# A change to a kernel

A Trainium2 kernel in raw Bass. Each change is traced through the code before it is run; then its result is given, and at the end why.

## The inputs

From the reference program:

~~~python
kernel_name = 'mk_cond_resid_d2_seqx_r8_3fe478'
~~~

The reference program's inputs, by name, type and shape:

~~~text
x: float32 [8, 128, 128]
itok_B_0_8: int32 [8]
itok_B_0_2: int32 [8]
L0_cond_W1: float32 [10, 128, 32]
L0_cond_b1: float32 [10, 32]
L0_cond_W2: float32 [10, 32, 128]
L0_cond_b2: float32 [10, 128]
L0_cond_gamma: float32 [10, 128]
L0_cond_beta: float32 [10, 128]
L1_cond_expert_wi: float32 [4, 128, 512]
L1_cond_expert_wo: float32 [4, 512, 128]
L1_cond_share_wi: float32 [3, 128, 512]
L1_cond_share_wo: float32 [3, 512, 128]
L1_cond_gate_vecs: float32 [3, 4]
L1_cond_gate_w1: float32 [512, 128]
L1_cond_gate_w2: float32 [128, 4]
~~~

## The kernel

This version passes the check below. Parts that the changes do not touch are left out, as marked.

~~~python
from contextlib import ExitStack
import concourse.bass as bass
from concourse import mybir
def conditional_residual_mlps(
    nc: bass.Bass,
    x: bass.AP,
    language: bass.AP,
    kind: bass.AP,
    W1: bass.AP,
    b1: bass.AP,
    W2: bass.AP,
    b2: bass.AP,
    gamma: bass.AP,
    beta: bass.AP,
    expert_wi: bass.AP,
    expert_wo: bass.AP,
    share_wi: bass.AP,
    share_wo: bass.AP,
    gate_vecs: bass.AP,
    gate_w1: bass.AP,
    gate_w2: bass.AP,
    out: bass.AP,
):
# ... lines 24 to 26 left out
    ALU = mybir.AluOpType
    ACT = mybir.ActivationFunctionType
    AX = mybir.AxisListType
    B, S, D = x.shape
    L, _, A = W1.shape
    E, _, F = expert_wi.shape
    SH = share_wi.shape[0]
    T = gate_vecs.shape[0]
    G = SH + 1
    P = 128
    HB = P // A
    NH = B // HB
    HT = HB * S
    FC = F // P
    M = SH + E
    EPS = 1e-5
    assert S == P and D == P and HT == 512 and E == T + 1 and NH == 2 and FC == 4
    ALL, PARTS = None, (0, 1)
    SIZES = (2, 3, 4)
    SLOT_OF = [(par, i) for par in range(2) for i in range(len(SIZES))]
    SLOTS = len(SLOT_OF)
    RUNS = ([("shared", 0, m, ALL) for m in range(SH - 1)]
# ... lines 49 to 51 left out
    SETS, RING = SH + SLOTS, 4
    BUFS = SH + RING
    NQ, NK = 2 * len(SIZES), B + 1
    STEPS = {0: {3: 3, 4: 3, 5: -3, 6: 3}, 1: {0: 1, 2: 1, 3: -2, 4: 4, 5: 1, 6: -2, 7: 1}, 2: {0: 4, 4: -4},
             3: {1: -2, 3: 2, 5: -2, 6: 2, 8: -2}, 4: {3: -2, 4: 2, 6: -2}, 5: {4: -2}}
    UNITS = [(r, c) for r in range(len(RUNS)) for c in range(FC)]
    FIRST_SLOT, END_SLOT = SH - 1, SH - 1 + SLOTS
    LAST = len(RUNS) - 1
    GATE_RUN = LAST - SH
    WARM = 8
    NBUF = 3
    AHEAD = NBUF - 1
    PAIR = 2
    PAIRS = B // PAIR
    GATES = [END_SLOT * FC + 6, (GATE_RUN + 1) * FC + 1]
    BY_POOL = (0, 1)
    MIXTURE_AT = [[(4 + i, i % G, 2 + i // G) for i in range(2 * G)],
                  [(4, 0, HB), (5, 0, HB + 1), (6, 1, HB), (7, 1, HB + 1), (9, 2, HB), (10, 2, HB + 1)]]
    E_AT = {(FIRST_SLOT + 3) * FC + 2 + b: [b] for b in range(B)}
    O_AT = {END_SLOT * FC + 2: [0, 1], END_SLOT * FC + 3: [2, 3], END_SLOT * FC + 4: [4]}
    O_AT.update({END_SLOT * FC + b: [b] for b in range(HB + 1, B)})
    SET_ORDER = [0, 1] + list(range(SH, SETS)) + [2]
    HIGH_AT = {2: [(3, 0)], 3: [(3, 1)], 6: [(4, 0)], 7: [(4, 1)], 9: [(5, 0)], 10: [(5, 1)]}
    for n, w in enumerate(SET_ORDER[5:]):
        HIGH_AT.update({(n + 3) * FC: [(w, 0)], (n + 3) * FC + 2: [(w, 1)]})
    RESULTS = {10: 0, 12: 1}
    ctx = ExitStack()
    with ctx:
        def sb(name, shape, dt=f32):
            return ctx.enter_context(nc.sbuf_tensor(name, shape, dt))
        def sem(name):
            return ctx.enter_context(nc.semaphore(name))
        x_in = sb("x_in", [P, B, D])
# ... lines 85 to 87 left out
        W1s = sb("W1s", [P, B, A])
# ... lines 89 to 91 left out
        gv = sb("gv", [P, T, E])
        gw1 = sb("gw1", [P, G, D])
        gw2 = sb("gw2", [P, G])
        w_raw = sb("w_raw", [P, 2, BUFS, F])
        ident = sb("ident", [P, P])
# ... lines 97 to 104 left out
        xT = sb("xT", [P, B * S])
        ha = sb("ha", [P, PAIRS, S])
# ... lines 107 to 116 left out
        wh = sb("wh", [P, 2, SETS, F], f32r)
        wl = sb("wl", [P, 2, SETS, F], f32r)
# ... lines 119 to 124 left out
        kind_f = sb("kind_f", [P, B])
        seq_no = sb("seq_no", [P, NK])
        key = sb("key", [P, B])
        sq = sb("sq", [P, B, B])
# ... lines 129 to 133 left out
        N_TAB = B + 2 * NQ
        tab = sb("tab", [P, N_TAB])
        tab_i = sb("tab_i", [P, N_TAB], i32)
# ... lines 137 to 151 left out
        bank = [ctx.enter_context(nc.psum_tensor(f"bank{n}", [P, 512], f32)) for n in range(8)]
        h_ps = bank[0:NBUF]
        b1_ps = bank[1]
        cols_ps = bank[0]
        acc = bank[3:5]
        xt_ps = [bank[5], bank[3]]
        w1_ps = bank[6]
        y_ps = [bank[7], bank[4], bank[5], bank[7]]
        zt_ps = [bank[1:3], [bank[6], bank[5]]]
        gh_ps = bank[6]
# ... lines 162 to 164 left out
        s_lang, s_kind, s_b1in, s_par, s_gv, s_gate = (
            sem(n) for n in ("s_lang", "s_kind", "s_b1in", "s_par", "s_gv", "s_gate"))
        s_x = [sem(f"s_x_half{h}") for h in range(NH)]
        s_w1 = sem("s_w1")
        s_w1c = [sem(f"s_w1c_half{h}") for h in range(NH)]
        s_w2 = [sem(f"s_w2_pair{n}") for n in range(PAIRS)]
        s_wi = [sem(f"s_wi{w}") for w in range(SETS)]
# ... lines 172 to 184 left out
        s_xt = sem("s_xt")
        s_xtc = [sem(f"s_xtc_half{h}") for h in range(NH)]
        s_eps = sem("s_eps")
        s_dev = sem("s_dev")
        s_h0 = sem("s_h0")
# ... lines 190 to 202 left out
        s_wh = [sem(f"s_wh{w}") for w in range(SETS)]
        s_wl = [sem(f"s_wl{w}") for w in range(SETS)]
# ... lines 205 to 212 left out
        s_types = sem("s_types")
        s_steps = sem("s_steps")
        s_tab = sem("s_tab")
        s_wseq = sem("s_wseq")
        s_xs = sem("s_xs")
        s_back = sem("s_back")
        s_ec_even = sem("s_ec_even")
# ... lines 220 to 233 left out
        def half(h):
            return slice(h * HB, (h + 1) * HB)
        def cols(h):
            return slice(h * HT, (h + 1) * HT)
        def seq(b):
            return slice(b * S, (b + 1) * S)
        def pair(n):
            return slice(n * PAIR * S, (n + 1) * PAIR * S)
        def on_all(row):
            return row.rearrange("(a b) -> a b", a=1).to_broadcast([P, B])
        def set_of(r):
            return RUNS[r][2] if RUNS[r][0] == "shared" else r - FIRST_SLOT + SH
        def buf(w):
            return w if w < SH else SH + (w - SH) % RING
        def place(k, what):
            return B + SLOTS * what + k
        def size(k):
            return SIZES[SLOT_OF[k][1]]
        def tokens(row, part):
            if part is ALL:
                return row
            n = S // len(PARTS)
            return row.rearrange("p (s t) -> p s t", t=S)[:, :, part * n:(part + 1) * n]
        def packed(row, r):
            run = RUNS[r]
            if run[0] == "shared":
                return row if run[3] is ALL else row[:, 0:HT // len(PARTS)].rearrange("p (s t) -> p s t", s=HB)
            return row[:, 0:size(run[1]) * S].rearrange("p (s t) -> p s t", t=S)
        def acc_of(r):
            if RUNS[r][0] != "shared":
                return packed(acc[r % 2][:, :], r)
            _, h, m, part = RUNS[r]
            return tokens((last_acc if part is not ALL and m == SH - 1 else acc[r % 2])[:, :], part)
        results = list(RESULTS.values()) + list(range(len(RESULTS), PAIRS))
        block = ctx.enter_context(nc.Block())
        def loaded(engine, name, row, tops):
            regs = [engine.alloc_register(f"{name}{n}") for n in range(len(tops))]
            engine.reg_load(regs, row)
            return [engine.snap(reg, min_val=0, max_val=top) for reg, top in zip(regs, tops)]
        def load_starts(engine):
            engine.wait_ge(s_tab, 1)
            return loaded(engine, "start", tab_i[0:1, place(0, 0):place(SLOTS, 0)], [B - size(k) for k in range(SLOTS)])
        def load_adapters(engine, langs, h):
            engine.wait_ge(s_zero, 1)
            for b in range(h * HB, (h + 1) * HB):
                n, i = divmod(b, PAIR)
                engine.dma_start(W2z[A * i:A * i + A, n, i, :],
                                 W2[bass.ds(langs[b], 1), :, :].rearrange("l a d -> (l a) d")).then_inc(s_w2[n], 16)
        def load_wi(engine, w, src):
            if w >= SH + RING:
                engine.wait_ge(s_wl[w - RING], 2)
            engine.dma_start(w_raw[:, 0, buf(w), :], src).then_inc(s_wi[w], 16)
        def load_wo(engine, w, src):
            engine.dma_start(w_raw[:, 1, buf(w), :].rearrange("p (c d) -> p c d", d=D),
                             src.rearrange("(c p) d -> p c d", p=P)).then_inc(s_wo[w], 16)
        @block.sync
        def _(sp):
# ... lines 291 to 293 left out
            sp.dma_start(kind_p[:, :], on_all(kind)).then_inc(s_kind, 16)
            sp.dma_start(x_in[:, half(1), :], x[half(1), :, :].rearrange("b s d -> s b d")).then_inc(s_x[1], 16)
            def load_slot(k):
                e = experts[k]
                load_wi(sp, SH + k, expert_wi[bass.ds(e, 1), :, :].rearrange("e d f -> (e d) f"))
                load_wo(sp, SH + k, expert_wo[bass.ds(e, 1), :, :].rearrange("e f d -> (e f) d"))
            sp.wait_ge(s_lang, 16)
            langs = loaded(sp, "lang", lang_p[0:1, :], [L - 1] * B)
            load_adapters(sp, langs, 0)
            load_wi(sp, 0, share_wi[0, :, :])
            load_wo(sp, 0, share_wo[0, :, :])
            load_adapters(sp, langs, 1)
            load_wi(sp, 1, share_wi[1, :, :])
            load_wo(sp, 1, share_wo[1, :, :])
            sp.wait_ge(s_tab, 1)
            experts = loaded(sp, "expert", tab_i[0:1, place(0, 1):place(SLOTS, 1)], [E - 1] * SLOTS)
            for k in range(RING):
                load_slot(k)
            ranks = loaded(sp, "rank", tab_i[0:1, 0:B], [B - 1] * B)
            def placed(b):
                return xs[:, :, :, :].bitcast(f32)[:, bass.ds(ranks[b], 1), :, :]
            def given(b):
                return x1hl[:, b:b + 1, :, :].bitcast(f32)
            sp.wait_ge(s_x1h, PAIRS // 2)
            sp.wait_ge(s_x1l, PAIRS // 2)
            for b in range(HB):
                sp.dma_start(placed(b), given(b)).then_inc(s_xs, 16)
# ... lines 321 to 337 left out
        def _(pool):
            chain = [0]
            def link(ins):
                chain[0] += 1
                ins.then_inc(s_pool, 1)
                pool.wait_ge(s_pool, chain[0])
# ... lines 344 to 350 left out
            nc.gpsimd.affine_select(out=ident[:, :], in_=ident[:, :], compare_op=ALU.not_equal, fill=1.0,
                                    base=0, pattern=[[-1, P]], channel_multiplier=1).then_inc(s_ident, 1)
            pool.wait_ge(s_zero, 1)
            for i in range(PAIR):
                k = A * (PAIR + i)
                pool.dma_start(W2z[k:k + L, :, i, :], b2.rearrange("l (n d) -> l n d", n=1)
                               .to_broadcast([L, PAIRS, D])).then_inc(s_par, 16)
            pool.dma_start(gv[:, :, :].rearrange("p t e -> p (t e)"),
                           gate_vecs.rearrange("(o t) e -> o (t e)", o=1).to_broadcast([P, T * E])).then_inc(s_gv, 16)
            nc.gpsimd.memset(eps[:, :], EPS).then_inc(s_eps, 1)
            link(nc.gpsimd.memset(steps[:, :, :, :], 0.0))
            for q, at in STEPS.items():
                for k, v in at.items():
                    nc.gpsimd.memset(steps[:, :, q, k:k + 1], float(v)).then_inc(s_steps, 1)
            for par in range(2):
                nc.gpsimd.memset(steps[:, par, len(SIZES):, 0:1], 2.0 + par).then_inc(s_steps, 1)
            def pick_adapters():
                pool.wait_ge(s_lang, 16)
                langs = loaded(pool, "lang", lang_p[0:1, HB:B], [L - 1] * HB)
                pool.wait_ge(s_w1, 16)
                for b, lang in zip(range(HB, B), langs):
                    nc.gpsimd.tensor_copy(W1s[:, b:b + 1, :], W1t[:, bass.ds(lang, 1), :]).then_inc(s_w1c[1], 1)
            def weights_low(w, ks=(0, 1)):
                for k in ks:
                    pool.wait_ge(s_wh[w], k + 1)
                    nc.gpsimd.tensor_tensor(wl[:, k, w, :], w_raw[:, k, buf(w), :],
                                            wh[:, k, w, :].bitcast(f32), ALU.subtract).then_inc(s_wl[w], 1)
            def placed_low(n):
                pool.wait_ge(s_x1h, n + 1)
                for b in range(n * PAIR, (n + 1) * PAIR):
                    at = bass.ds(ranks[b], 1)
                    nc.gpsimd.tensor_tensor(xs[:, at, 1, :], x1T[:, seq(b)].rearrange("p (a s) -> p a s", a=1),
                                            xs[:, at, 0, :].bitcast(f32), ALU.subtract).then_inc(s_xsl, 1)
            def sequence_weights():
                pool.wait_ge(s_types, 1)
                pool.wait_ge(s_gvq, 2)
                link(nc.gpsimd.tensor_tensor(gq[:, :, :], gq[:, :, :], gm[:, :].unsqueeze(2).to_broadcast([P, T, E]),
                                             ALU.mult))
                for par, ts, e in ((0, slice(0, 1), 0), (0, slice(1, 3), 2), (1, slice(0, 2), 1), (1, slice(2, 3), 3)):
                    n = ts.stop - ts.start
                    link(nc.gpsimd.tensor_tensor(picked[:, par, ts, :], of_type[:, ts, :],
                                                 gq[:, ts, e:e + 1].to_broadcast([P, n, B]), ALU.mult))
                link(nc.gpsimd.tensor_tensor(w_seq[:, :, :], picked[:, :, 0, :], picked[:, :, 1, :], ALU.add))
                nc.gpsimd.tensor_tensor(w_seq[:, :, :], w_seq[:, :, :], picked[:, :, 2, :], ALU.add).then_inc(s_wseq, 1)
            pick_adapters()
            pool.wait_ge(s_tab, 1)
            ranks = dict(zip(range(HB, B), loaded(pool, "rank", tab_i[0:1, HB:B], [B - 1] * HB)))
            weights_low(0, (0,))
            pool.wait_ge(s_x1l, PAIRS // 2)
            weights_low(0, (1,))
            weights_low(1)
            weights_low(SET_ORDER[2], (0,))
            placed_low(2)
            weights_low(SET_ORDER[2], (1,))
            placed_low(3)
            for w in SET_ORDER[3:7]:
                weights_low(w)
            sequence_weights()
            for w in SET_ORDER[7:]:
                weights_low(w)
            pool.wait_ge(s_g, 1)
            for b in BY_POOL:
                link(nc.gpsimd.tensor_tensor(prod[:, :, :], mix[:, :, seq(b)],
# ... lines 414 to 432 left out
        def _(act):
# ... lines 434 to 437 left out
            nc.scalar.activation(one[:, 1:2], one[:, 0:1], ACT.Sqrt)
            act.wait_ge(s_lang, 16)
            langs = loaded(act, "lang", lang_p[0:1, 0:HB], [L - 1] * HB)
            def pick_adapters():
                act.wait_ge(s_w1, 16)
                for b in range(HB):
                    nc.scalar.activation(W1s[:, b:b + 1, :], W1t[:, bass.ds(langs[b], 1), :],
                                         ACT.Copy).then_inc(s_w1c[0], 1)
            def standard_deviation(n):
                act.wait_ge(s_eps, 1)
                act.wait_ge(s_mv, PAIR * (n + 1))
                b = slice(n * PAIR, (n + 1) * PAIR)
                nc.scalar.activation(deviation[:, b], mv[:, b, 1], ACT.Sqrt, bias=eps[:, :]).then_inc(s_dev, 1)
            def add_beta(bs):
                act.wait_ge(s_colsc, 1)
                act.wait_ge(s_xtc[bs[0] // HB], 1)
                for b in bs:
                    nc.scalar.activation(xT_beta[:, seq(b)], xT[:, seq(b)], ACT.Identity,
                                         bias=cols_c[:, 1, b:b + 1]).then_inc(s_xb[b // HB], 1)
            def adapter_relu(h):
                act.wait_ge(s_h0, h + 1)
                act.wait_ge(s_b1c, 1)
                for n in (2 * h, 2 * h + 1):
                    nc.scalar.activation(ha[0:PAIR * A, n, :], w1_ps[0:PAIR * A, seq(n)], ACT.Relu,
                                         bias=b1_c[:, n:n + 1]).then_inc(s_h0a, 1)
            def x1_high(n):
                act.wait_ge(s_x1, n + 1)
                if n >= PAIRS // 2:
                    for b in range(n * PAIR, (n + 1) * PAIR):
                        ins = nc.scalar.activation(xs[:, bass.ds(ranks[b], 1), 0, :],
                                                   x1T[:, seq(b)].rearrange("p (a s) -> p a s", a=1), ACT.Copy)
                    ins.then_inc(s_x1h, 1)
                    return
                nc.scalar.activation(x1hl[:, n * PAIR:(n + 1) * PAIR, 0, :],
                                     x1T[:, pair(n)].rearrange("p (b s) -> p b s", s=S), ACT.Copy).then_inc(s_x1h, 1)
            def weights_high(w, k):
                act.wait_ge((s_wi, s_wo)[k][w], 16)
                nc.scalar.activation(wh[:, k, w, :], w_raw[:, k, buf(w), :], ACT.Copy).then_inc(s_wh[w], 1)
            def hidden_high(u):
                act.wait_ge(s_mm1, u + 1)
                if u >= NBUF:
                    act.wait_ge(s_mm2, u - NBUF + 1)
                r = UNITS[u][0]
                nc.scalar.activation(packed(hh[:, u % NBUF, :], r), packed(h_ps[u % NBUF][:, :], r),
                                     ACT.Relu).then_inc(s_hh, 1)
            def shared_output(r):
                _, h, m, part = RUNS[r]
                act.wait_ge(s_mm2, (r + 1) * FC)
                dst, src = tokens(mix[:, 1 + m, cols(h)], part), acc_of(r)
                if r == GATE_RUN:
                    dst, src = dst[:, :, 0], src[:, :, 0]
                nc.scalar.activation(dst, src, ACT.Copy).then_inc(s_out, 1)
            def slot_output(r):
                act.wait_ge(s_mm2, (r + 1) * FC)
                k = RUNS[r][1]
                if SLOT_OF[k][1]:
                    act.wait_ge(s_out, r)
                nc.scalar.activation(es[:, SLOT_OF[k][0], bass.ds(starts[k], size(k)), :], acc_of(r),
                                     ACT.Copy).then_inc(s_out, 1)
            def even_part(b):
                act.wait_ge(s_out, FIRST_SLOT + len(SIZES))
                act.wait_ge(s_wseq, 1)
                nc.scalar.activation(mix[:, 0, seq(b)].rearrange("p (a s) -> p a s", a=1),
                                     es[:, 0, bass.ds(ranks[b], 1), :], ACT.Copy,
                                     scale=w_seq[:, 0, b:b + 1]).then_inc(s_ec_even, 1)
            def gate_exp(h):
                act.wait_ge(s_gd, h + 1)
                nc.scalar.activation(ge[:, h, :, :], ge[:, h, :, :], ACT.Exp).then_inc(s_ge, 1)
            def result(n):
                act.wait_ge(s_ot, results.index(n) + 1)
                nc.scalar.activation(o_sb[:, n * PAIR:(n + 1) * PAIR, :].rearrange("p b d -> p (b d)"),
                                     t_ps[n][:, 0:PAIR * S], ACT.Copy).then_inc(s_o, 1)
            def gate_vec_exp():
                act.wait_ge(s_gvq, 1)
                nc.scalar.activation(gq[:, :, :], gq[:, :, :], ACT.Exp).then_inc(s_gve, 1)
            pick_adapters()
            add_beta((0, 1))
            adapter_relu(0)
            add_beta((2, 3))
            act.wait_ge(s_xt, 2)
            nc.scalar.activation(xT[:, cols(1)], xt_ps[1][:, :], ACT.Copy).then_inc(s_xtc[1], 1)
            standard_deviation(0)
            adapter_relu(1)
            weights_high(0, 0)
            standard_deviation(1)
            x1_high(0)
            add_beta((4, 5))
            x1_high(1)
            weights_high(0, 1)
            add_beta((6, 7))
            act.wait_ge(s_tab, 1)
            ranks = dict(zip(range(HB, B), loaded(act, "rank", tab_i[0:1, HB:B], [B - 1] * HB)))
            for u, (r, c) in enumerate(UNITS):
                hidden_high(u)
                if u == 0:
# ... lines 533 to 536 left out
                if u in (3, 4):
                    x1_high(u - 1)
                if u == 2:
                    ranks.update(zip(range(HB), loaded(act, "rank_", tab_i[0:1, 0:HB], [B - 1] * HB)))
                    starts = loaded(act, "start", tab_i[0:1, place(0, 0):place(SLOTS, 0)],
                                    [B - size(k) for k in range(SLOTS)])
                if u == 15:
# ... lines 544 to 560 left out
        def _(dve):
            chain = [0]
            def link(ins):
                chain[0] += 1
                ins.then_inc(s_dve, 1)
                dve.wait_ge(s_dve, chain[0])
# ... lines 567 to 579 left out
            def tt(dst, a, b, op):
                link(nc.vector.tensor_tensor(dst, a, b, op))
            def stt(dst, a, scalar, b, op0, op1):
                link(nc.vector.scalar_tensor_tensor(out=dst, in0=a, scalar=scalar, in1=b, op0=op0, op1=op1))
            def total(dst, src):
                link(nc.vector.tensor_reduce(dst, src, AX.X, ALU.add))
            def one_seq(row):
                return row.rearrange("p (a s) -> p a s", a=1)
            def across(v, n):
                return v.unsqueeze(1).to_broadcast([P, n, v.shape[1]])
            def down(v, n):
                return v.unsqueeze(2).to_broadcast([P, v.shape[1], n])
            def sort_by_type():
                dve.wait_ge(s_kind, 16)
                dve.wait_ge(s_seqno, 1)
                no_b = seq_no[:, 0:B]
                link(nc.vector.tensor_copy(kind_f[:, :], kind_p[:, :]))
                tt(below[:, :, :], across(kind_f[:, :], 2), down(seq_no[:, 1:3], B), ALU.is_lt)
                total(split[:, :], below[:, :, :])
                tt(reached[:, :, :], down(split[:, :], NK), across(seq_no[:, :], 2), ALU.is_ge)
                stt(key[:, :], kind_f[:, :], float(B), no_b, ALU.mult, ALU.add)
                tt(sq[:, :, :], across(key[:, :], B), down(key[:, :], B), ALU.is_lt)
                total(tab[:, 0:B], sq[:, :, :])
            def slot_tables():
                dve.wait_ge(s_steps, sum(len(at) for at in STEPS.values()) + 2)
                tt(taken[:, :, :, :], steps[:, :, :, :], reached[:, :, :].unsqueeze(2).to_broadcast([P, 2, NQ, NK]),
                   ALU.mult)
                total(tab[:, B:].rearrange("p (w s i) -> p s w i", w=2, s=2),
                      taken[:, :, :, :].rearrange("p s (w i) k -> p s w i k", w=2))
                nc.vector.tensor_copy(tab_i[:, :], tab[:, :]).then_inc(s_tab, 1)
            def types():
                nc.vector.tensor_tensor(of_type[:, :, :], across(kind_f[:, :], T), down(seq_no[:, 0:T], B),
                                        ALU.is_equal).then_inc(s_types, 1)
            def gate_vec_shift():
                dve.wait_ge(s_gv, 16)
                link(nc.vector.tensor_scalar(gv[:, :, :], gv[:, :, :], 10.0, None, ALU.mult))
                link(nc.vector.tensor_reduce(gm[:, :], gv[:, :, :], AX.X, ALU.max))
                nc.vector.tensor_tensor(gq[:, :, :], gv[:, :, :], gm[:, :].unsqueeze(2).to_broadcast([P, T, E]),
                                        ALU.subtract).then_inc(s_gvq, 1)
            def gate_vec_sum():
                dve.wait_ge(s_gve, 1)
                link(nc.vector.tensor_reduce(gs[:, :], gq[:, :, :], AX.X, ALU.add))
                nc.vector.reciprocal(gm[:, :], gs[:, :]).then_inc(s_gvq, 1)
            def load_ranks(lo, hi):
                dve.wait_ge(s_tab, 1)
                return dict(zip(range(lo, hi), loaded(dve, f"rank{lo}_", tab_i[0:1, lo:hi], [B - 1] * (hi - lo))))
            def norm_stats(n):
                dve.wait_ge(s_y, n + 1)
                for b in range(n * PAIR, (n + 1) * PAIR):
                    nc.vector.bn_stats(stats[:, b, :], y_ps[n][:, seq(b % PAIR)]).then_inc(s_stat, 1)
                for b in range(n * PAIR, (n + 1) * PAIR):
                    dve.wait_ge(s_stat, b + 1)
                    nc.vector.bn_aggr(mv[:, b, :], stats[:, b, :]).then_inc(s_mv, 1)
            def norm_apply(n):
                dve.wait_ge(s_dev, n + 1)
                both = slice(n * PAIR, (n + 1) * PAIR)
                nc.vector.reciprocal(rstd[:, both], deviation[:, both]).then_inc(s_rstd, 1)
                dve.wait_ge(s_rstd, n + 1)
                for b in range(n * PAIR, (n + 1) * PAIR):
                    dve.wait_ge(s_mv, b + 1)
                    nc.vector.tensor_scalar(z[:, b, :], y_ps[n][:, seq(b % PAIR)], mv[:, b, 0:1], rstd[:, b:b + 1],
                                            ALU.subtract, ALU.mult).then_inc(s_z, 1)
            def x1_transposed(n):
                h, k = divmod(n, 2)
                dve.wait_ge(s_zt, n + 1)
                dve.wait_ge(s_xb[h], PAIR * (k + 1))
                for i in range(PAIR):
                    b = n * PAIR + i
                    ins = nc.vector.scalar_tensor_tensor(out=x1T[:, seq(b)], in0=zt_ps[h][k][:, seq(i)],
                                                         scalar=cols_c[:, 0, b:b + 1], in1=xT_beta[:, seq(b)],
                                                         op0=ALU.mult, op1=ALU.add)
                ins.then_inc(s_x1, 1)
            def x1_low(n):
                dve.wait_ge(s_x1h, n + 1)
                b = slice(n * PAIR, (n + 1) * PAIR)
                nc.vector.tensor_tensor(x1hl[:, b, 1, :], x1T[:, pair(n)].rearrange("p (b s) -> p b s", s=S),
                                        x1hl[:, b, 0, :].bitcast(f32), ALU.subtract).then_inc(s_x1l, 1)
            def hidden_low(u):
                dve.wait_ge(s_hh, u + 1)
                r = UNITS[u][0]
                nc.vector.scalar_tensor_tensor(out=packed(hl[:, u % NBUF, :], r),
                                               in0=packed(h_ps[u % NBUF][:, :], r), scalar=0.0,
                                               in1=packed(hh[:, u % NBUF, :].bitcast(f32), r), op0=ALU.max,
                                               op1=ALU.subtract).then_inc(s_hl, 1)
            def odd_part(b):
                dve.wait_ge(s_out, END_SLOT)
                if b == 0:
                    dve.wait_ge(s_ec_even, B)
                nc.vector.scalar_tensor_tensor(out=one_seq(mix[:, 0, seq(b)]), in0=es[:, 1, bass.ds(ranks[b], 1), :],
                                               scalar=w_seq[:, 1, b:b + 1], in1=one_seq(mix[:, 0, seq(b)]),
                                               op0=ALU.mult, op1=ALU.add).then_inc(s_ec, 1)
            def gate_products(h):
                dve.wait_ge(s_ga, h + 1)
                nc.vector.scalar_tensor_tensor(out=gprod[:, h, :, :],
                                               in0=gh_ps[:, 0:HB].unsqueeze(2).to_broadcast([P, HB, G]), scalar=0.0,
                                               in1=gw2[:, :].unsqueeze(1).to_broadcast([P, HB, G]), op0=ALU.max,
                                               op1=ALU.mult).then_inc(s_gp, 1)
            def gate_shift(h):
                dve.wait_ge(s_gl, h + 1)
                logits = gl_ps[:, 0:HB * G].rearrange("p (b g) -> p b g", g=G)
                link(nc.vector.tensor_reduce(gmax[:, h, :], logits, AX.X, ALU.max))
                nc.vector.tensor_tensor(ge[:, h, :, :], logits, gmax[:, h, :].unsqueeze(2).to_broadcast([P, HB, G]),
                                        ALU.subtract).then_inc(s_gd, 1)
            def gate_weights(h):
                dve.wait_ge(s_ge, h + 1)
                link(nc.vector.tensor_reduce(gsum[:, h, :], ge[:, h, :, :], AX.X, ALU.add))
                link(nc.vector.reciprocal(grec[:, h, :], gsum[:, h, :]))
                nc.vector.tensor_tensor(g[:, h, :, :], ge[:, h, :, :], grec[:, h, :].unsqueeze(2).to_broadcast([P, HB, G]),
                                        ALU.mult).then_inc(s_g, 1)
                dve.wait_ge(s_g, h + 1)
# ... lines 690 to 703 left out
                    chain[0] += 1
                    ins.then_inc(s_dve, 1)
                    done[b] = chain[0]
            dve.wait_ge(s_xt, 1)
            nc.vector.tensor_copy(xT[:, cols(0)], xt_ps[0][:, :]).then_inc(s_xtc[0], 1)
            dve.wait_ge(s_b1p, 1)
            nc.vector.tensor_copy(b1_c[:, :], b1_ps[0:PAIR * A, 0:PAIRS]).then_inc(s_b1c, 1)
            dve.wait_ge(s_cols, 1)
            nc.vector.tensor_copy(cols_c[:, :, :].rearrange("p n b -> p (n b)"), cols_ps[:, 0:2 * B]).then_inc(s_colsc, 1)
            sort_by_type()
            norm_stats(0)
            slot_tables()
            norm_apply(0)
            norm_stats(1)
            dve.wait_ge(s_colsc, 1)
            x1_transposed(0)
            norm_apply(1)
            x1_low(0)
            x1_transposed(1)
            x1_low(1)
            types()
            norm_stats(2)
            norm_stats(3)
            for u, (r, c) in enumerate(UNITS):
# ... lines 728 to 758 left out
            nc.vector.tensor_copy(o_sb[:, B - PAIR:B, :].rearrange("p b d -> p (b d)"),
                                  t_ps[PAIRS - 1][:, 0:PAIR * S]).then_inc(s_o, 1)
        @block.tensor
        def _(pe):
            def transpose_x(h):
                pe.wait_ge(s_x[h], 16)
                for j in range(HB):
                    mm = nc.tensor.transpose(xt_ps[h][:, seq(j)], x_in[:, h * HB + j, :], ident[:, :])
                mm.then_inc(s_xt, 1)
            def adapter_in(h):
                pe.wait_ge(s_xtc[h], 1)
                pe.wait_ge(s_w1c[h], HB)
                if h:
                    pe.wait_ge(s_h0a, PAIR)
                for j in range(HB):
                    n, i = divmod(h * HB + j, PAIR)
                    mm = nc.tensor.matmul(w1_ps[A * i:A * i + A, seq(n)], W1s[:, h * HB + j, :], xT[:, seq(h * HB + j)],
                                          start=True, stop=True, skip_group_check=True)
                mm.then_inc(s_h0, 1)
            def adapter_bias():
                for i in range(PAIR):
                    mm = nc.tensor.matmul(b1_ps[A * i:A * i + A, 0:PAIRS], b1_l[:, :], onehot[0:L, i:B:PAIR],
                                          start=True, stop=True, skip_group_check=True)
                mm.then_inc(s_b1p, 1)
            def residual(n):
                pe.wait_ge(s_xtc[n // 2], 1)
                if n == 3:
                    pe.wait_ge(s_z, PAIR)
                for i in range(PAIR):
                    nc.tensor.matmul(y_ps[n][:, seq(i)], xT[:, seq(n * PAIR + i)], ident[:, :], is_transpose=True,
                                     start=(i == 0), stop=False, skip_group_check=True)
            def adapter_out(n):
                if n == 0:
                    pe.wait_ge(s_par, 16 * PAIR)
                    pe.wait_ge(s_hot, PAIR)
                pe.wait_ge(s_w2[n], 16 * PAIR)
                pe.wait_ge(s_h0a, n + 1)
                nc.tensor.matmul(y_ps[n][:, pair(0)], ha[:, n, :], W2z[:, n, :, :],
                                 start=False, stop=True, skip_group_check=True).then_inc(s_y, 1)
            def transpose_z(n):
                h, k = divmod(n, 2)
                pe.wait_ge(s_z, PAIR * (n + 1))
                if n == 2:
                    pe.wait_ge(s_h0a, PAIRS)
                for i in range(PAIR):
                    mm = nc.tensor.transpose(zt_ps[h][k][:, seq(i)], z[:, n * PAIR + i, :], ident[:, :])
                mm.then_inc(s_zt, 1)
            def first_product(u):
                r, c = UNITS[u]
                run, w = RUNS[r], set_of(r)
                if c == 0 and r <= END_SLOT:
                    pe.wait_ge(s_wh[w], 1)
                    pe.wait_ge(s_wl[w], 1)
                if run == ("slot", 0) and c == 0:
                    pe.wait_ge(s_xs, 16 * HB)
                    pe.wait_ge(s_x1h, PAIRS)
                    pe.wait_ge(s_xsl, HB)
                if run == ("shared", 1, 0, PARTS[0]) and c == 0:
# ... lines 817 to 827 left out
                nc.tensor.matmul(dst, wl[:, 0, w, chunk], high, start=False, stop=False)
                nc.tensor.matmul(dst, wh[:, 0, w, chunk], low, start=False, stop=True).then_inc(s_mm1, 1)
            def opening_products():
                w = set_of(0)
                pe.wait_ge(s_wh[w], 1)
                pe.wait_ge(s_wl[w], 1)
                for n in range(PAIRS // 2):
                    pe.wait_ge(s_x1h, n + 1)
                    high, low = (x1hl[:, n * PAIR:(n + 1) * PAIR, i, :] for i in range(2))
                    def with_high(u):
                        dst, chunk = h_ps[u][:, pair(n)], slice(u * P, (u + 1) * P)
                        nc.tensor.matmul(dst, wh[:, 0, w, chunk], high, start=True, stop=False, skip_group_check=True)
                        nc.tensor.matmul(dst, wl[:, 0, w, chunk], high, start=False, stop=False, skip_group_check=True)
                    def with_low(u):
                        return nc.tensor.matmul(h_ps[u][:, pair(n)], wh[:, 0, w, u * P:(u + 1) * P], low, start=False,
                                                stop=True, skip_group_check=True)
                    with_high(0)
                    if n == 0:
                        with_high(1)
                        transpose_z(1)
                        pe.wait_ge(s_x1l, 1)
                        with_low(0)
                        with_low(1)
                    else:
                        pe.wait_ge(s_x1l, 2)
                        with_low(0).then_inc(s_mm1, 1)
                        with_high(1)
                        with_low(1).then_inc(s_mm1, 1)
# ... lines 856 to 869 left out
            def gate_hidden(h):
                for i in range(G):
                    mm = nc.tensor.matmul(gh_ps[:, 0:HB], gw1[:, i, :], mix[:, i, cols(h)][:, 0:HT:S],
                                          start=(i == 0), stop=(i == G - 1))
                mm.then_inc(s_ga, 1)
            def gate_logits(h):
                pe.wait_ge(s_gp, h + 1)
                nc.tensor.matmul(gl_ps[:, 0:HB * G], ones[:, :], gprod[:, h, :, :].rearrange("p b g -> p (b g)"),
                                 start=True, stop=True).then_inc(s_gl, 1)
            def transpose_result(n):
                if n < PAIRS // 2 and results.index(n):
                    pe.wait_ge(s_o, results.index(n))
                for i in range(PAIR):
                    b, dst = n * PAIR + i, t_ps[n][:, seq(i)]
                    if b in BY_POOL:
                        pe.wait_ge(s_part, BY_POOL.index(b) + 1)
                    else:
                        pe.wait_ge(s_comb, b + 1 - len(BY_POOL))
                    mm = nc.tensor.transpose(dst, comb[:, b, :], ident[:, :])
                mm.then_inc(s_ot, 1)
            def raise_clock():
                for _ in range(WARM):
                    nc.tensor.matmul(acc[1][:, :], warm[:, 0:P], warm[:, :], start=True, stop=True)
# ... lines 893 to 912 left out
            starts = load_starts(pe)
            transpose_z(0)
            adapter_out(2)
            residual(3)
            adapter_out(3)
            opening_products()
            for u, (r, c) in enumerate(UNITS):
# ... lines 920 to 939 left out
_INS = ['x', 'itok_B_0_8', 'itok_B_0_2', 'L0_cond_W1', 'L0_cond_b1', 'L0_cond_W2', 'L0_cond_b2', 'L0_cond_gamma',
        'L0_cond_beta', 'L1_cond_expert_wi', 'L1_cond_expert_wo', 'L1_cond_share_wi', 'L1_cond_share_wo',
        'L1_cond_gate_vecs', 'L1_cond_gate_w1', 'L1_cond_gate_w2']
def kernel(**inputs):
# ... lines 944 to 949 left out
    for name in _INS:
        a = _np.ascontiguousarray(inputs[name])
        arrays[f"in_{name}_dram"] = a
        args.append(nc.dram_tensor(f"in_{name}_dram", a.shape, _mybir.dt.from_np(a.dtype), kind="ExternalInput").ap())
    shape = inputs['x'].shape
    args.append(nc.dram_tensor("out_0_dram", shape, _mybir.dt.from_np(_np.dtype('float32')),
# ... lines 956 to 960 left out
~~~

## The check

Each version is built for the chip and then run in the instruction-level simulator with its race detector on. The run must end, and the outputs must be finite and agree with the reference within bounds. A version can fail by a data race, a semaphore race, a deadlock, NaN or inf, wrong values, a read of memory that it has not written, or a refusal by the build. The simulator fills memory that was never written with NaN and refuses most reads of bytes that still belong to an earlier tile.

## Change 1, to the kernel above

~~~diff
--- before.py
+++ after.py
@@ -154,8 +154,8 @@
         b1_ps = bank[1]
         cols_ps = bank[0]
         acc = bank[3:5]
-        xt_ps = [bank[5], bank[3]]
-        w1_ps = bank[6]
+        xt_ps = [[bank[5], bank[2]], [bank[3], bank[3]]]
+        w1_ps = [bank[6], bank[5], bank[6], bank[3]]
         y_ps = [bank[7], bank[4], bank[5], bank[7]]
         zt_ps = [bank[1:3], [bank[6], bank[5]]]
         gh_ps = bank[6]
@@ -213,6 +213,9 @@
         s_types = sem("s_types")
         s_steps = sem("s_steps")
         s_tab = sem("s_tab")
+        s_rank = sem("s_rank")
+        s_w0h = sem("s_w0h")
+        s_w0l = sem("s_w0l")
         s_wseq = sem("s_wseq")
         s_xs = sem("s_xs")
         s_back = sem("s_back")
@@ -247,6 +250,8 @@
             return w if w < SH else SH + (w - SH) % RING
         def place(k, what):
             return B + SLOTS * what + k
+        def part_of(i):
+            return slice(i * F // 2, (i + 1) * F // 2)
         def size(k):
             return SIZES[SLOT_OF[k][1]]
         def tokens(row, part):
@@ -273,10 +278,10 @@
         def load_starts(engine):
             engine.wait_ge(s_tab, 1)
             return loaded(engine, "start", tab_i[0:1, place(0, 0):place(SLOTS, 0)], [B - size(k) for k in range(SLOTS)])
-        def load_adapters(engine, langs, h):
+        def load_adapters(engine, langs, n):
             engine.wait_ge(s_zero, 1)
-            for b in range(h * HB, (h + 1) * HB):
-                n, i = divmod(b, PAIR)
+            for i in range(PAIR):
+                b = n * PAIR + i
                 engine.dma_start(W2z[A * i:A * i + A, n, i, :],
                                  W2[bass.ds(langs[b], 1), :, :].rearrange("l a d -> (l a) d")).then_inc(s_w2[n], 16)
         def load_wi(engine, w, src):
@@ -299,16 +304,18 @@
                 load_wo(sp, SH + k, expert_wo[bass.ds(e, 1), :, :].rearrange("e f d -> (e f) d"))
             sp.wait_ge(s_lang, 16)
             langs = loaded(sp, "lang", lang_p[0:1, :], [L - 1] * B)
-            load_adapters(sp, langs, 0)
+            load_adapters(sp, langs, 1)
             load_wi(sp, 0, share_wi[0, :, :])
             load_wo(sp, 0, share_wo[0, :, :])
-            load_adapters(sp, langs, 1)
+            load_adapters(sp, langs, 2)
+            load_adapters(sp, langs, 3)
             load_wi(sp, 1, share_wi[1, :, :])
             load_wo(sp, 1, share_wo[1, :, :])
             sp.wait_ge(s_tab, 1)
             experts = loaded(sp, "expert", tab_i[0:1, place(0, 1):place(SLOTS, 1)], [E - 1] * SLOTS)
             for k in range(RING):
                 load_slot(k)
+            sp.wait_ge(s_rank, 1)
             ranks = loaded(sp, "rank", tab_i[0:1, 0:B], [B - 1] * B)
             def placed(b):
                 return xs[:, :, :, :].bitcast(f32)[:, bass.ds(ranks[b], 1), :, :]
@@ -355,8 +362,6 @@
                 k = A * (PAIR + i)
                 pool.dma_start(W2z[k:k + L, :, i, :], b2.rearrange("l (n d) -> l n d", n=1)
                                .to_broadcast([L, PAIRS, D])).then_inc(s_par, 16)
-            pool.dma_start(gv[:, :, :].rearrange("p t e -> p (t e)"),
-                           gate_vecs.rearrange("(o t) e -> o (t e)", o=1).to_broadcast([P, T * E])).then_inc(s_gv, 16)
             nc.gpsimd.memset(eps[:, :], EPS).then_inc(s_eps, 1)
             link(nc.gpsimd.memset(steps[:, :, :, :], 0.0))
             for q, at in STEPS.items():
@@ -375,6 +380,11 @@
                     pool.wait_ge(s_wh[w], k + 1)
                     nc.gpsimd.tensor_tensor(wl[:, k, w, :], w_raw[:, k, buf(w), :],
                                             wh[:, k, w, :].bitcast(f32), ALU.subtract).then_inc(s_wl[w], 1)
+            def first_low(i):
+                pool.wait_ge((s_w0h, s_wh[0])[i], 1)
+                nc.gpsimd.tensor_tensor(wl[:, 0, 0, part_of(i)], w_raw[:, 0, 0, part_of(i)],
+                                        wh[:, 0, 0, part_of(i)].bitcast(f32),
+                                        ALU.subtract).then_inc((s_w0l, s_wl[0])[i], 1)
             def placed_low(n):
                 pool.wait_ge(s_x1h, n + 1)
                 for b in range(n * PAIR, (n + 1) * PAIR):
@@ -393,16 +403,19 @@
                 link(nc.gpsimd.tensor_tensor(w_seq[:, :, :], picked[:, :, 0, :], picked[:, :, 1, :], ALU.add))
                 nc.gpsimd.tensor_tensor(w_seq[:, :, :], w_seq[:, :, :], picked[:, :, 2, :], ALU.add).then_inc(s_wseq, 1)
             pick_adapters()
-            pool.wait_ge(s_tab, 1)
-            ranks = dict(zip(range(HB, B), loaded(pool, "rank", tab_i[0:1, HB:B], [B - 1] * HB)))
-            weights_low(0, (0,))
+            pool.dma_start(gv[:, :, :].rearrange("p t e -> p (t e)"),
+                           gate_vecs.rearrange("(o t) e -> o (t e)", o=1).to_broadcast([P, T * E])).then_inc(s_gv, 16)
+            first_low(0)
+            first_low(1)
             pool.wait_ge(s_x1l, PAIRS // 2)
             weights_low(0, (1,))
+            pool.wait_ge(s_rank, 1)
+            ranks = dict(zip(range(HB, B), loaded(pool, "rank", tab_i[0:1, HB:B], [B - 1] * HB)))
             weights_low(1)
             weights_low(SET_ORDER[2], (0,))
             placed_low(2)
+            placed_low(3)
             weights_low(SET_ORDER[2], (1,))
-            placed_low(3)
             for w in SET_ORDER[3:7]:
                 weights_low(w)
             sequence_weights()
@@ -438,6 +451,7 @@
             nc.scalar.activation(one[:, 1:2], one[:, 0:1], ACT.Sqrt)
             act.wait_ge(s_lang, 16)
             langs = loaded(act, "lang", lang_p[0:1, 0:HB], [L - 1] * HB)
+            load_adapters(act, langs, 0)
             def pick_adapters():
                 act.wait_ge(s_w1, 16)
                 for b in range(HB):
@@ -450,15 +464,16 @@
                 nc.scalar.activation(deviation[:, b], mv[:, b, 1], ACT.Sqrt, bias=eps[:, :]).then_inc(s_dev, 1)
             def add_beta(bs):
                 act.wait_ge(s_colsc, 1)
-                act.wait_ge(s_xtc[bs[0] // HB], 1)
+                h, j = divmod(bs[0], HB)
+                act.wait_ge(s_xtc[h], 1 if h else j // PAIR + 1)
                 for b in bs:
                     nc.scalar.activation(xT_beta[:, seq(b)], xT[:, seq(b)], ACT.Identity,
                                          bias=cols_c[:, 1, b:b + 1]).then_inc(s_xb[b // HB], 1)
             def adapter_relu(h):
-                act.wait_ge(s_h0, h + 1)
                 act.wait_ge(s_b1c, 1)
                 for n in (2 * h, 2 * h + 1):
-                    nc.scalar.activation(ha[0:PAIR * A, n, :], w1_ps[0:PAIR * A, seq(n)], ACT.Relu,
+                    act.wait_ge(s_h0, n + 1)
+                    nc.scalar.activation(ha[0:PAIR * A, n, :], w1_ps[n][0:PAIR * A, seq(n)], ACT.Relu,
                                          bias=b1_c[:, n:n + 1]).then_inc(s_h0a, 1)
             def x1_high(n):
                 act.wait_ge(s_x1, n + 1)
@@ -470,6 +485,10 @@
                     return
                 nc.scalar.activation(x1hl[:, n * PAIR:(n + 1) * PAIR, 0, :],
                                      x1T[:, pair(n)].rearrange("p (b s) -> p b s", s=S), ACT.Copy).then_inc(s_x1h, 1)
+            def first_high(i):
+                act.wait_ge(s_wi[0], 16)
+                nc.scalar.activation(wh[:, 0, 0, part_of(i)], w_raw[:, 0, 0, part_of(i)],
+                                     ACT.Copy).then_inc((s_w0h, s_wh[0])[i], 1)
             def weights_high(w, k):
                 act.wait_ge((s_wi, s_wo)[k][w], 16)
                 nc.scalar.activation(wh[:, k, w, :], w_raw[:, k, buf(w), :], ACT.Copy).then_inc(s_wh[w], 1)
@@ -511,22 +530,21 @@
                 act.wait_ge(s_gvq, 1)
                 nc.scalar.activation(gq[:, :, :], gq[:, :, :], ACT.Exp).then_inc(s_gve, 1)
             pick_adapters()
+            adapter_relu(0)
             add_beta((0, 1))
-            adapter_relu(0)
+            act.wait_ge(s_xt, PAIR + 1)
+            nc.scalar.activation(xT[:, cols(1)], xt_ps[1][0][:, :], ACT.Copy).then_inc(s_xtc[1], 1)
+            standard_deviation(0)
             add_beta((2, 3))
-            act.wait_ge(s_xt, 2)
-            nc.scalar.activation(xT[:, cols(1)], xt_ps[1][:, :], ACT.Copy).then_inc(s_xtc[1], 1)
-            standard_deviation(0)
+            standard_deviation(1)
+            first_high(0)
             adapter_relu(1)
-            weights_high(0, 0)
-            standard_deviation(1)
+            first_high(1)
             x1_high(0)
-            add_beta((4, 5))
             x1_high(1)
             weights_high(0, 1)
+            add_beta((4, 5))
             add_beta((6, 7))
-            act.wait_ge(s_tab, 1)
-            ranks = dict(zip(range(HB, B), loaded(act, "rank", tab_i[0:1, HB:B], [B - 1] * HB)))
             for u, (r, c) in enumerate(UNITS):
                 hidden_high(u)
                 if u == 0:
@@ -537,7 +555,9 @@
                 if u in (3, 4):
                     x1_high(u - 1)
                 if u == 2:
-                    ranks.update(zip(range(HB), loaded(act, "rank_", tab_i[0:1, 0:HB], [B - 1] * HB)))
+                    act.wait_ge(s_rank, 1)
+                    ranks = dict(enumerate(loaded(act, "rank", tab_i[0:1, 0:B], [B - 1] * B)))
+                    act.wait_ge(s_tab, 1)
                     starts = loaded(act, "start", tab_i[0:1, place(0, 0):place(SLOTS, 0)],
                                     [B - size(k) for k in range(SLOTS)])
                 if u == 15:
@@ -589,24 +609,24 @@
                 return v.unsqueeze(1).to_broadcast([P, n, v.shape[1]])
             def down(v, n):
                 return v.unsqueeze(2).to_broadcast([P, v.shape[1], n])
-            def sort_by_type():
+            def slot_tables():
                 dve.wait_ge(s_kind, 16)
                 dve.wait_ge(s_seqno, 1)
-                no_b = seq_no[:, 0:B]
                 link(nc.vector.tensor_copy(kind_f[:, :], kind_p[:, :]))
                 tt(below[:, :, :], across(kind_f[:, :], 2), down(seq_no[:, 1:3], B), ALU.is_lt)
                 total(split[:, :], below[:, :, :])
                 tt(reached[:, :, :], down(split[:, :], NK), across(seq_no[:, :], 2), ALU.is_ge)
-                stt(key[:, :], kind_f[:, :], float(B), no_b, ALU.mult, ALU.add)
-                tt(sq[:, :, :], across(key[:, :], B), down(key[:, :], B), ALU.is_lt)
-                total(tab[:, 0:B], sq[:, :, :])
-            def slot_tables():
                 dve.wait_ge(s_steps, sum(len(at) for at in STEPS.values()) + 2)
                 tt(taken[:, :, :, :], steps[:, :, :, :], reached[:, :, :].unsqueeze(2).to_broadcast([P, 2, NQ, NK]),
                    ALU.mult)
                 total(tab[:, B:].rearrange("p (w s i) -> p s w i", w=2, s=2),
                       taken[:, :, :, :].rearrange("p s (w i) k -> p s w i k", w=2))
-                nc.vector.tensor_copy(tab_i[:, :], tab[:, :]).then_inc(s_tab, 1)
+                nc.vector.tensor_copy(tab_i[:, B:], tab[:, B:]).then_inc(s_tab, 1)
+            def sort_by_type():
+                stt(key[:, :], kind_f[:, :], float(B), seq_no[:, 0:B], ALU.mult, ALU.add)
+                tt(sq[:, :, :], across(key[:, :], B), down(key[:, :], B), ALU.is_lt)
+                total(tab[:, 0:B], sq[:, :, :])
+                nc.vector.tensor_copy(tab_i[:, 0:B], tab[:, 0:B]).then_inc(s_rank, 1)
             def types():
                 nc.vector.tensor_tensor(of_type[:, :, :], across(kind_f[:, :], T), down(seq_no[:, 0:T], B),
                                         ALU.is_equal).then_inc(s_types, 1)
@@ -621,7 +641,7 @@
                 link(nc.vector.tensor_reduce(gs[:, :], gq[:, :, :], AX.X, ALU.add))
                 nc.vector.reciprocal(gm[:, :], gs[:, :]).then_inc(s_gvq, 1)
             def load_ranks(lo, hi):
-                dve.wait_ge(s_tab, 1)
+                dve.wait_ge(s_rank, 1)
                 return dict(zip(range(lo, hi), loaded(dve, f"rank{lo}_", tab_i[0:1, lo:hi], [B - 1] * (hi - lo))))
             def norm_stats(n):
                 dve.wait_ge(s_y, n + 1)
@@ -704,23 +724,24 @@
                     chain[0] += 1
                     ins.then_inc(s_dve, 1)
                     done[b] = chain[0]
-            dve.wait_ge(s_xt, 1)
-            nc.vector.tensor_copy(xT[:, cols(0)], xt_ps[0][:, :]).then_inc(s_xtc[0], 1)
+            for n in range(PAIRS // 2):
+                dve.wait_ge(s_xt, n + 1)
+                nc.vector.tensor_copy(xT[:, pair(n)], xt_ps[0][n][:, pair(n)]).then_inc(s_xtc[0], 1)
             dve.wait_ge(s_b1p, 1)
             nc.vector.tensor_copy(b1_c[:, :], b1_ps[0:PAIR * A, 0:PAIRS]).then_inc(s_b1c, 1)
             dve.wait_ge(s_cols, 1)
             nc.vector.tensor_copy(cols_c[:, :, :].rearrange("p n b -> p (n b)"), cols_ps[:, 0:2 * B]).then_inc(s_colsc, 1)
-            sort_by_type()
+            slot_tables()
             norm_stats(0)
-            slot_tables()
+            norm_stats(1)
             norm_apply(0)
-            norm_stats(1)
+            norm_apply(1)
             dve.wait_ge(s_colsc, 1)
             x1_transposed(0)
-            norm_apply(1)
+            x1_transposed(1)
             x1_low(0)
-            x1_transposed(1)
             x1_low(1)
+            sort_by_type()
             types()
             norm_stats(2)
             norm_stats(3)
@@ -763,25 +784,27 @@
             def transpose_x(h):
                 pe.wait_ge(s_x[h], 16)
                 for j in range(HB):
-                    mm = nc.tensor.transpose(xt_ps[h][:, seq(j)], x_in[:, h * HB + j, :], ident[:, :])
-                mm.then_inc(s_xt, 1)
+                    mm = nc.tensor.transpose(xt_ps[h][j // PAIR][:, seq(j)], x_in[:, h * HB + j, :], ident[:, :])
+                    if j == HB - 1 or (h == 0 and j % PAIR == PAIR - 1):
+                        mm.then_inc(s_xt, 1)
             def adapter_in(h):
-                pe.wait_ge(s_xtc[h], 1)
-                pe.wait_ge(s_w1c[h], HB)
                 if h:
                     pe.wait_ge(s_h0a, PAIR)
                 for j in range(HB):
                     n, i = divmod(h * HB + j, PAIR)
-                    mm = nc.tensor.matmul(w1_ps[A * i:A * i + A, seq(n)], W1s[:, h * HB + j, :], xT[:, seq(h * HB + j)],
+                    pe.wait_ge(s_xtc[h], 1 if h else n + 1)
+                    pe.wait_ge(s_w1c[h], j + 1)
+                    mm = nc.tensor.matmul(w1_ps[n][A * i:A * i + A, seq(n)], W1s[:, h * HB + j, :], xT[:, seq(h * HB + j)],
                                           start=True, stop=True, skip_group_check=True)
-                mm.then_inc(s_h0, 1)
+                    if i == PAIR - 1:
+                        mm.then_inc(s_h0, 1)
             def adapter_bias():
                 for i in range(PAIR):
                     mm = nc.tensor.matmul(b1_ps[A * i:A * i + A, 0:PAIRS], b1_l[:, :], onehot[0:L, i:B:PAIR],
                                           start=True, stop=True, skip_group_check=True)
                 mm.then_inc(s_b1p, 1)
             def residual(n):
-                pe.wait_ge(s_xtc[n // 2], 1)
+                pe.wait_ge(s_xtc[n // 2], 2 if n == 1 else 1)
                 if n == 3:
                     pe.wait_ge(s_z, PAIR)
                 for i in range(PAIR):
@@ -809,6 +832,9 @@
                 if c == 0 and r <= END_SLOT:
                     pe.wait_ge(s_wh[w], 1)
                     pe.wait_ge(s_wl[w], 1)
+                if u == FC // 2:
+                    pe.wait_ge(s_wh[w], 1)
+                    pe.wait_ge(s_wl[w], 1)
                 if run == ("slot", 0) and c == 0:
                     pe.wait_ge(s_xs, 16 * HB)
                     pe.wait_ge(s_x1h, PAIRS)
@@ -829,8 +855,8 @@
                 nc.tensor.matmul(dst, wh[:, 0, w, chunk], low, start=False, stop=True).then_inc(s_mm1, 1)
             def opening_products():
                 w = set_of(0)
-                pe.wait_ge(s_wh[w], 1)
-                pe.wait_ge(s_wl[w], 1)
+                pe.wait_ge(s_w0h, 1)
+                pe.wait_ge(s_w0l, 1)
                 for n in range(PAIRS // 2):
                     pe.wait_ge(s_x1h, n + 1)
                     high, low = (x1hl[:, n * PAIR:(n + 1) * PAIR, i, :] for i in range(2))
@@ -844,7 +870,6 @@
                     with_high(0)
                     if n == 0:
                         with_high(1)
-                        transpose_z(1)
                         pe.wait_ge(s_x1l, 1)
                         with_low(0)
                         with_low(1)
@@ -913,6 +938,7 @@
             starts = load_starts(pe)
             transpose_z(0)
             adapter_out(2)
+            transpose_z(1)
             residual(3)
             adapter_out(3)
             opening_products()
~~~

### Trace

1. Hunks in order.
- Banks: `xt_ps` becomes banks 5, 2 (half 0) and 3, 3; `w1_ps` becomes banks 6, 5, 6, 3.
- New semaphores `s_rank`, `s_w0h`, `s_w0l`; helper `part_of`.
- `load_adapters` goes per pair. SP loads pairs 1, 2, 3 and ACT loads pair 0. SP waits on `s_rank` before its ranks.
- Pool: the `gv` DMA moves after `pick_adapters`; `first_low` halves `wl[:, 0, 0]`; ranks load later; `placed_low(3)` comes earlier.
- ACT: `add_beta` and `adapter_relu` wait per pair; `first_high`; a new prologue order; ranks load at `u == 2`.
- DVE: `slot_tables` runs before `sort_by_type`, and the `tab_i` copy is split; two `xT` copies; a new prologue order.
- PE: finer increments in `transpose_x` and `adapter_in`; a wait at `u == FC // 2`; `transpose_z(1)` moves ahead of `residual(3)`.

2. Transposes of x. For h=0, j=0,1 write bank 5 columns 0:256 and j=2,3 write bank 2 columns 256:512. `s_xt` rises at j=1 and j=3, so it reads 1, 2; half 1 adds one at j=3 and gives 3. DVE copy n reads `xt_ps[0][n][:, pair(n)]`, which are those same columns, after `s_xt` n+1. ACT waits `s_xt, PAIR + 1` = 3. The counts agree, and while DVE reads bank 5 the PE is in bank 2.

3. Does `adapter_in(0)` write bank 5 while DVE still reads x there? Pair 0 writes bank 6 after `s_xtc[0]` 1. Pair 1 (j=2,3) writes bank 5 only after `pe.wait_ge(s_xtc[h], 1 if h else n + 1)`, that is 2, so both copies are done. `s_w1c` counts j+1. Its half-0 increments come from ACT, a strict FIFO; those of half 1 come from Pool, where each core takes instructions in order and completion needs all cores. Value j+1 therefore covers `W1s` entry j.

4. `adapter_in(1)`: pair 2 reuses bank 6 after `s_h0a` 2, hence after both relus of half 0. Pair 3 uses bank 3 after `s_xtc[1]` 1, hence after ACT's copy out of bank 3. `s_h0` rises once per pair to 4, and relu n waits n+1. While ACT reads bank 6 the PE writes bank 5 or 3, so no bank is shared.

5. Later owners of those banks.
- Bank 5 becomes `y_ps[2]`: `residual(2)` waits `s_xtc[1]` 1, and ACT issues that copy after `adapter_relu(0)`. The Trainium skill's PSUM page calls the ScalarE queue strict FIFO, so the copy's increment follows the read of `w1_ps[1]`.
- Bank 3 becomes `acc[0]`: `adapter_out(3)` waits `s_h0a` 4 ahead of all products.
- Bank 6 becomes `zt_ps[1][0]`: `transpose_z(2)` waits `s_h0a` 4.
- Bank 2 becomes `zt_ps[0][1]`: `transpose_z(1)` waits `s_z` 4, behind the DVE copies in queue order.

6. Accumulate bits: the w1 products use `start=True` and never add. `residual` starts with `start=(i == 0)`, which clears the whole bank over all 128 partitions, so bits left by x or w1 data in bank 5 do not reach y. That start rule follows the Trainium skill's PSUM page on `first_mm`.

7. `transpose_z(1)` moved: can it hang? It needs `norm_apply(1)`, which needs `s_dev` 2, so ACT must reach `standard_deviation(1)`. Ahead of that in ACT stand relu(0), `add_beta((0, 1))`, the copy at `s_xt` 3, `standard_deviation(0)` and `add_beta((2, 3))`. `s_mv` 4 needs `adapter_out(1)`. PE's prologue is left out; `s_y` values 1, 2, 3 per pair imply that pair 1 precedes `adapter_out(2)`. `adapter_out(2)` needs relu(1), which ACT issues after `first_high(0)`; that waits only for the `s_wi[0]` DMA. No edge returns to the moved transpose.

8. DVE prologue: `slot_tables` needs `s_kind`, `s_seqno` and Pool's `s_steps`, issued before Pool's `pick_adapters`. Then stats 0 and 1, apply 0 and 1, `x1_transposed(0)` and (1). The latter needs `s_zt` 2 and `s_xb[0]` 4; ACT has done both `add_beta` pairs by then. `x1_low(0)` needs `x1_high(0)`, and ACT reaches it after relu(1) and `first_high(1)`. The chain moves forward.

9. Opening products: `with_high(1)` writes bank 1 after `s_x1h` 1, hence after DVE read `zt_ps[0][0]`. Bank 2 is first written as `h_ps[2]` after the n=1 pass waited `s_x1h` 2, hence after `x1_transposed(1)`. Dropping the inner `transpose_z(1)` leaves `s_zt` with its single increment for n=1, now ahead of the opening.

10. Halved weights: F = 512, so part 0 is columns 0:256, exactly chunks u=0,1. The opening waits `s_w0h` and `s_w0l`. Chunks 2, 3 wait at u=2 for `s_wh[0]` and `s_wl[0]` 1, which only `first_high(1)` and `first_low(1)` supply first. `weights_high(0, 1)` makes `s_wh[0]` 2, which `weights_low(0, (1,))` awaits. Every byte has its writer; the rest of `first_product` is left out.

11. Rank table: is any rank read before `s_rank`? `tab_i[:, B:]` is copied with `s_tab` and `tab_i[:, 0:B]` with `s_rank`. SP, Pool, ACT and `load_ranks` wait `s_rank` before columns 0:B; PE and the expert loads read from B up after `s_tab`. ACT's first printed use is `x1_high(2)` at u=3, one trip after the load at u=2; the lines under `u == 0` are left out. `kind_f` and `split` are chained by `link` before `sort_by_type` reads `kind_f`.

12. Is there a cycle through `s_rank`? DVE reaches `sort_by_type` after `x1_low(1)`, which needs ACT's `x1_high(1)`, before the unit loop. Pool needs `s_rank` before `weights_low(1)`; unit 4 needs that, and DVE needs no unit before the sort. SP has already queued its first `RING` slot loads.

13. `placed_low(3)` now precedes `weights_low(3, (1,))` and waits `s_x1h` 4, set at ACT's u=4. Unit 4 belongs to run 1 and set 1, whose low parts Pool finished. The first use of set 3 is at u=8, which already needs `s_xsl` 8. `weights_high(3, 1)` sits at u=3. This closes.

14. ACT's adapter DMAs: `langs[0]`, `langs[1]` are loaded there, `s_zero` is awaited, and `s_w2[0]` still totals 32. The W2z rows are 0:64, apart from the b2 rows at 64 and 96. The `gv` DMA depends only on earlier Pool work, and its reader waits `s_gv` 16.

15. Weighing: no fault was found. The riskiest access is the adapter product into bank 5, just read as transposed x and next used as `y_ps[2]`; `pe.wait_ge(s_xtc[h], 1 if h else n + 1)` closes its front, and the ACT order behind `s_xtc[1]` closes its back. The residual doubt is the unseen PE prologue. The forecast is a pass.

Verdict before the run: it passes the check (chance of passing: 86 in 100).

### Result

The version passed the check. It also gave the right result on a Trainium2 chip.

## Why change 1 passed

A near version failed with a data race:

~~~text
PsumBankConflict: PSUM bank conflict (core 0): DVE READ(bank5) and the earlier PE WRITE(bank5) both use PSUM bank 5, partitions 0-31, and nothing orders them: the earlier instruction is PE instruction #12 and engine DVE is only synchronized with PE instructions through #10.
Prior Instruction I-1454 :  PE Matmult out=[dt.float32@bank5_set+384:[[512, 128], [1, 128]]] in=[dt.float32@ident_set:[[128, 128], [1, 128]], dt.float32@x_in_set+384:[[1024, 128], [1, 128]]] start_tensor_calc=True stop_tensor_calc=True is_transpose=True tile_size=(128, 128) tile_position=(0, 0)  update:S[s_xt]++1
[cut]
~~~

From that version to this one (the hunks that bear on the fault; 3 others are left out):

~~~diff
--- before.py
+++ after.py
@@ -155,6 +155,6 @@
         cols_ps = bank[0]
         acc = bank[3:5]
-        xt_ps = [bank[5], bank[3]]
-        w1_ps = bank[6]
+        xt_ps = [[bank[5], bank[2]], [bank[3], bank[3]]]
+        w1_ps = [bank[6], bank[5], bank[6], bank[3]]
         y_ps = [bank[7], bank[4], bank[5], bank[7]]
         zt_ps = [bank[1:3], [bank[6], bank[5]]]
@@ -727,5 +727,5 @@
             for n in range(PAIRS // 2):
                 dve.wait_ge(s_xt, n + 1)
-                nc.vector.tensor_copy(xT[:, pair(n)], xt_ps[0][:, pair(n)]).then_inc(s_xtc[0], 1)
+                nc.vector.tensor_copy(xT[:, pair(n)], xt_ps[0][n][:, pair(n)]).then_inc(s_xtc[0], 1)
             dve.wait_ge(s_b1p, 1)
             nc.vector.tensor_copy(b1_c[:, :], b1_ps[0:PAIR * A, 0:PAIRS]).then_inc(s_b1c, 1)
@@ -785,5 +785,5 @@
                 pe.wait_ge(s_x[h], 16)
                 for j in range(HB):
-                    mm = nc.tensor.transpose(xt_ps[h][:, seq(j)], x_in[:, h * HB + j, :], ident[:, :])
+                    mm = nc.tensor.transpose(xt_ps[h][j // PAIR][:, seq(j)], x_in[:, h * HB + j, :], ident[:, :])
                     if j == HB - 1 or (h == 0 and j % PAIR == PAIR - 1):
                         mm.then_inc(s_xt, 1)
~~~

The easiest place to break was the early copy of the first half of x. `s_xt` now rises after j=1, so DVE starts reading pair 0 while PE still issues the j=2 and j=3 transposes. The line that keeps this safe is `xt_ps = [[bank[5], bank[2]], [bank[3], bank[3]]]`: with `xt_ps[h][j // PAIR]`, j=2 and 3 write bank 2, while DVE reads `xt_ps[0][n]`, which is bank 5 for n=0.

The near version kept the early increment but one bank per half. Its message names a PE transpose writing bank 5 at +384, that is j=3, as PE instruction #12. DVE is synchronized only through #10, which fits the increment at j=1. The DVE read is likely the pair 0 `tensor_copy`. Its columns 0:256 differ from the written ones, but columns do not matter: the Trainium skill's PSUM page forbids two engines on one bank and quadrant at once, and the message says the same for partitions 0-31.

Before the change the single bank was safe, because `mm.then_inc(s_xt, 1)` stood after all four transposes and DVE read only then. Bank 5 is next written by `adapter_in` for pair 1, after `s_xtc[0]` reaches 2. The version passed in the simulator and on the chip.

The trace in hindsight. The forecast was right, and step 2 decided it: split columns sit in split banks, so the read of bank 5 runs beside writes to bank 2. Steps 3 and 5 close the reuse of bank 5.

Step 13 is false where it says "already needs `s_xsl` 8": the printed wait is `pe.wait_ge(s_xsl, HB)`, and HB is 4, since HT = HB * S = 512 with S = 128. Its conclusion stands, as `placed_low(2)` and `placed_low(3)` give 2 each.

Step 7 inferred PE's order from `s_y`, as the prologue is left out; steps 10 and 11 also named left-out lines. The pass settles the open doubt about that prologue for these runs.

To carry over. When a semaphore increment is moved earlier so that one engine reads part of a PSUM result while TensorE still writes the rest, check that the two parts lie in different banks (or quadrants); disjoint columns of one bank are not enough.
